# A change to a kernel

A Trainium2 kernel in raw Bass. Each change is traced through the code before it is run; then its result is given, and at the end why.

## The inputs

From the reference program:

~~~python
kernel_name = 'mk_xattn_ffn_d1_seqx_r4_22b2cf'
~~~

The reference program's inputs, by name, type and shape:

~~~text
x: float32 [16, 256, 256]
ctx_1024: float32 [16, 120, 256]
L0_xattn_Wq: float32 [256, 256]
L0_xattn_bq: float32 [256]
L0_xattn_Wk: float32 [256, 256]
L0_xattn_bk: float32 [256]
L0_xattn_Wv: float32 [256, 256]
L0_xattn_bv: float32 [256]
L0_ffn_Wr: float32 [8, 256]
L0_ffn_br: float32 [8]
L0_ffn_W1: float32 [8, 1024, 256]
L0_ffn_b1: float32 [8, 1024]
L0_ffn_W2: float32 [8, 256, 1024]
L0_ffn_b2: float32 [8, 256]
L0_ffn_ln_w: float32 [256]
L0_ffn_ln_b: float32 [256]
~~~

## The kernel

This version passes the check below. Parts that the changes do not touch are left out, as marked.

~~~python
from contextlib import ExitStack
import concourse.bass as bass
from concourse import mybir
F32 = mybir.dt.float32
F16 = mybir.dt.float16
BF16 = mybir.dt.bfloat16
I32 = mybir.dt.int32
U32 = mybir.dt.uint32
ALU = mybir.AluOpType
ACT = mybir.ActivationFunctionType
AX = mybir.AxisListType
P = 128
EPS_LN = 1e-5
EPS_FFN = 1e-12
W_SCALE = 64.0
def at_least(eng, sem, n):
    if not (isinstance(n, int) and n <= 0):
        eng.wait_ge(sem, n)
def alone(eng, sem, n, tally):
    if not (isinstance(n, int) and n <= 0):
        eng.wait_ge(sem, n)
        eng.sem_inc(tally, 1)
def build(nc, x, ctx_in, Wq, bq, Wk, bk, Wv, bv, Wr, br, W1, b1, W2, b2, ln_w, ln_b, out):
    NB, SQ, D = x.shape
    SK = ctx_in.shape[1]
    E, FF, _ = W1.shape
    KD = D // P
    KF = FF // P
    TJ = SQ // P
    NT = NB * TJ
    TOK = NB * SQ
    TOPK = 2
    TB = 2
    BT = TB * P
    FULL = TOPK * TOK // BT
    SHORT = E - 1
    BLOCKS = FULL + SHORT
    PER_EXPERT = TOK // P
    FIRST = 4
    PAIR_OF = E * PER_EXPERT // TB
    FAR = 1 << 20
    NOWHERE = 99
    OPEN = E * (BT - 1) + SHORT * P
    ON_TIME = 8
    ON_TIME_AT = 11
    UNITS = E * PER_EXPERT + E * TB
    SCALE = float(D) ** -0.5
    assert KD == 2 and TJ == 2 and NB == 2 * E and FULL % 4 == 0 and SHORT % 2 == 1 and SK <= P
    SEATS = E * PER_EXPERT
    tokens_dram = nc.dram_tensor("tokens_dram", (TOK, D + E), F32).ap()
    sums_dram = nc.dram_tensor("sums_dram", (TOK + UNITS * P, D), F32).ap()
# ... lines 52 to 58 left out
    with ExitStack() as stack:
        def sb(name, shape, dt=F32):
            return stack.enter_context(nc.sbuf_tensor(name, shape, dt))
        def sem(name):
            return stack.enter_context(nc.semaphore(name))
        def sem2(name):
            return [sem(f"{name}{i}") for i in range(2)]
        WE = KF * D
# ... lines 67 to 73 left out
        before = sb("before", [P, P], BF16)
# ... lines 75 to 111 left out
        def piece(rows, cols):
            cut[0] += cols
            return work[0:rows, cut[0] - cols:cut[0]]
# ... lines 115 to 153 left out
        n_odd, reach, full_c, odd_c, held, key_c, rank, over, moved, at_f, at_o, at, at_b, both = (
            work[:, 480 + 2 * i:481 + 2 * i] for i in range(14))
# ... lines 156 to 181 left out
        PAIRS = (NB - ON_TIME) // 2
        PT = 2 * TJ
# ... lines 184 to 187 left out
        bank = [stack.enter_context(nc.psum_tensor(f"bank{i}", [P, 512], F32)) for i in range(8)]
# ... lines 189 to 205 left out
        HB = len(f_h)
        SETTLED = (FIRST + SHORT + 1) // 2
# ... lines 208 to 210 left out
        def tiles(m, p):
            return 1 if isinstance(m, int) and FIRST <= 2 * m + p < FIRST + SHORT else TB
        def landed(m, p):
            if isinstance(m, int):
                return 16 * sum(tiles(i, p) for i in range(m))
            return 16 * TB * m - 16 * len([j for j in range(FIRST, FIRST + SHORT) if j % 2 == p])
        def quarters(j, q):
            return min(HB, 2 * q + 2) if isinstance(j, int) and j == FIRST + SHORT else q + 1
        consts_pool = sem("consts_pool")
        pool_self = sem("pool_self")
# ... lines 221 to 229 left out
        dve_self = sem("dve_self")
# ... lines 231 to 256 left out
        hot_ready = sem("hot_ready")
        seats_mm = sem("seats_mm")
        seats_ready = sem("seats_ready")
        spare_ready = sem("spare_ready")
# ... lines 261 to 314 left out
        N_SMALL = 6
        PEEL = 8
        GROUPS = 3
        LATE = 4
        SLOTS = (1, 3)
        TOPS = 4
        SLOTTED = 5
        def group_of(t, project, i):
            if project is not None and i < GROUPS:
                m, p = project
                return GROUPS * (2 * m + p) + i, (i + p) % 2, p, p, m, i, i == 0
            if not isinstance(t, int) or t <= NB:
                return None
            if t > NB + 4:
# ... lines 329 to 333 left out
            return GROUPS * NB + 4 * r + i, i % 2, r % 2, r // 2, 4 * (r % 2) + i, GROUPS, i == 0
        def late_groups(do, first, end):
            for n in range(first, end):
                do(NB + 5 + n // 4, None, n % 4)
        def steps(eng, step, last):
            def one(m, u):
                back = []
                for d in range(8):
                    t = 2 * m + u
                    inside = not isinstance(t, int) or 0 <= t - d < NB
                    back.append((m - (d + 1 - u) // 2, (u + d) % 2) if inside else None)
                step(2 * m + u, u, *back)
            for t in range(PEEL):
                one(t // 2, t % 2)
            with eng.Fori(PEEL // 2, NB // 2) as m:
                one(m, 0)
                one(m, 1)
            for t in range(NB, NB + last):
                one(t // 2, t % 2)
        @block.sync
        def _(sp):
            def load_rows_in(m, p):
                b = 2 * m + p
                at_least(sp, x_loaded[p], 16 * m)
                sp.dma_start(x1[:, bass.ds(b, 1), :, :].rearrange("p a j d -> p (a j) d"), x_v[:, bass.ds(b, 1), :, :].rearrange("p a j d -> p (a j) d")).then_inc(x_loaded[p], 16)
                at_least(sp, ctxt_mm, b - 1)
                sp.dma_start(ctx_sb[p][0:SK, :], ctx_v[:, bass.ds(b, 1), :].rearrange("p a d -> p (a d)")).then_inc(ctx_loaded[p], 16)
            def load_weights(m, p):
                b = 2 * m + p
                at_least(sp, w_mm, GROUPS * (b - 1))
                if p:
                    dst = stage[1][:, :].rearrange("p (k f) -> p k f", k=KD)[:, :, 0:GROUPS * 2 * P]
                    src = w2_v[:, bass.ds(m, 1), :, 0:GROUPS * 2 * P]
                else:
                    dst = stage[0][:, 0:GROUPS * 2 * D].rearrange("p (c d) -> p c d", d=D)
                    src = w1_v[:, bass.ds(m, 1), 0:GROUPS * 2, :]
                sp.dma_start(dst, src.rearrange("p a c d -> p (a c) d")).then_inc(w_loaded[p], 16)
            def load_late(r):
                sp.wait_ge(w_mm, GROUPS * (NB - 1) if r == 0 else GROUPS * NB + 4 * (r - 1))
                e = slice(4 * (r % 2), 4 * (r % 2) + 4)
                if r < 2:
                    dst = stage[r % 2][:, :].rearrange("p (e c d) -> p e c d", e=4, d=D)
                    src = w1_v[:, e, GROUPS * 2:, :]
                else:
                    dst = stage[r % 2][:, :].rearrange("p (e k f) -> p e k f", e=4, k=KD)
                    src = w2_v[:, e, :, GROUPS * 2 * P:]
                for a in range(4):
                    ins = sp.dma_start(dst[:, a], src[:, a]).then_inc(w_loaded[r % 2], 16)
# ... lines 382 to 394 left out
            def store_gates(m, p):
                b = 2 * m + p
                sp.wait_ge(gated, b + 1)
                sp.dma_start(tok_v[:, bass.ds(b, 1), :, D:].rearrange("p a j e -> p (a j) e"), cw[p][:, :, :]).then_inc(cw_stored[p], 16)
            def step(t, u, measure, project, attend, renorm, route, publish, after, keep):
                ahead = measure is not None and not (isinstance(t, int) and t < 2)
                if ahead:
                    load_rows_in(*measure)
                if isinstance(t, int) and t in (NB, NB + 1, NB + 3):
                    load_late((NB, NB + 1, NB + 3).index(t))
                if route is not None:
# ... lines 406 to 418 left out
            def load_b2(j):
                e = sp.value_load(eid[0:1, j:j + 1], min_val=0, max_val=E - 1)
                at_least(sp, y_ready, j - 1)
                sp.dma_start(b2_now[j % 2], b2[bass.ds(e, 1), :].rearrange("a d -> (a d)").partition_broadcast(P)).then_inc(b2_loaded[j % 2], 16)
            def load_early(i):
                sp.wait_ge(scattered[0], landed(ON_TIME_AT + i, 0))
                sp.wait_ge(scattered[1], landed(ON_TIME_AT + i - 1, 1))
                at_least(sp, early_done, i - 1)
                sp.dma_start(z_now[i % 2], sums_v[:, i, :, :]).then_inc(early_loaded[i % 2], 16)
            def store_early(i):
                sp.wait_ge(early_done, i + 1)
                sp.dma_start(out_v[:, i, :, :], x1[:, i, :, :]).then_inc(stored, 16)
# ... lines 431 to 454 left out
        def _(pool):
# ... lines 456 to 491 left out
            def then_self(ins):
                tick[0] += 1
                ins.then_inc(pool_self, 1)
                pool.wait_ge(pool_self, tick[0])
            def norm(count, mean, var, nmu, ve, half, scale, shift, eps, ready):
                nc.gpsimd.tensor_scalar(nmu, mean, -1.0, None, ALU.mult)
                nc.gpsimd.tensor_scalar(ve, var, eps, None, ALU.add).then_inc(norm_self, 1)
                pool.wait_ge(norm_self, 2 * count + 1)
                nc.gpsimd.tensor_tensor(scale, ve, half, ALU.pow).then_inc(norm_self, 1)
                pool.wait_ge(norm_self, 2 * count + 2)
                nc.gpsimd.tensor_tensor(shift, nmu, scale, ALU.mult).then_inc(ready, 1)
            def step(t, u, measure, project, attend, renorm, route, publish, after, keep):
                if measure is not None or renorm is not None:
                    w = slice(0 if measure is not None else 1, 2 if renorm is not None else 1)
                    at_least(pool, xn_ready, min(t - 1, NB) if isinstance(t, int) else t - 1)
                    at_least(pool, xn2_ready, t - 4)
                    alone(pool, stats_ready, t + 1, tally_pool)
# ... lines 509 to 549 left out
            def give(m, p):
# ... lines 551 to 558 left out
                for t in range(tb):
                    if isinstance(m, int) and j == BLOCKS - 1 and t > 0:
                        alone(pool, y_ready, j + 1 + t, tally_pool)
                    nc.gpsimd.indirect_dma_start(
# ... lines 563 to 570 left out
            def norm_early(i):
                pool.wait_ge(early_stats, i + 1)
                nc.gpsimd.tensor_scalar(nmu[0][:, 0, :], mv[0][:, 0, :, 0], -1.0, None, ALU.mult)
                nc.gpsimd.tensor_scalar(ve[0][:, 0, :], mv[0][:, 0, :, 1], EPS_FFN, None, ALU.add).then_inc(early_norm, 1)
                pool.wait_ge(early_norm, 2 * i + 1)
                nc.gpsimd.tensor_tensor(rn[0][:, 0, 0, :], ve[0][:, 0, :], minus_half[:, 0, :], ALU.pow).then_inc(early_norm, 1)
                pool.wait_ge(early_norm, 2 * i + 2)
                nc.gpsimd.tensor_tensor(rn[0][:, 0, 1, :], nmu[0][:, 0, :], rn[0][:, 0, 0, :], ALU.mult).then_inc(early_rn, 1)
            def weigh_early(i):
                pool.wait_ge(early_zn, i + 1)
                nc.gpsimd.tensor_tensor(z_now[i % 2], z_now[i % 2], lnw_bc[:, :].unsqueeze(1).to_broadcast([P, TJ, D]),
                                        ALU.mult).then_inc(early_zw, 1)
# ... lines 583 to 585 left out
            def blocks_of(m, i=None):
                fetch(m + 1, 1)
                if i is not None:
                    norm_early(i)
                give(m, 0)
                if not isinstance(m, int) or 2 * (m + 2) < BLOCKS:
                    fetch(m + 2, 0)
                if i is not None:
                    weigh_early(i)
                give(m, 1)
# ... lines 596 to 607 left out
            def norm_pair(q):
                pool.wait_ge(stats3, q + 1)
                nc.gpsimd.tensor_scalar(nmu3[:, q, :], mv3[:, q, :, 0], -1.0, None, ALU.mult)
                nc.gpsimd.tensor_scalar(ve3[:, q, :], mv3[:, q, :, 1], EPS_FFN, None, ALU.add).then_inc(norm3_self, 1)
                pool.wait_ge(norm3_self, 2 * q + 1)
                nc.gpsimd.tensor_tensor(scale3[:, q, :], ve3[:, q, :],
                                        minus_half[:, :, :].rearrange("p w j -> p (w j)"), ALU.pow).then_inc(norm3_self, 1)
                pool.wait_ge(norm3_self, 2 * q + 2)
                nc.gpsimd.tensor_tensor(shift3[:, q, :], nmu3[:, q, :], scale3[:, q, :], ALU.mult).then_inc(rn3_ready, 1)
            def finish(b):
                pool.wait_ge(zw_ready, b - ON_TIME + 1)
                nc.gpsimd.tensor_tensor(z_all[:, b, :, :], z_all[:, b, :, :], x1[:, b, :, :], ALU.add).then_inc(o_ready, 1)
# ... lines 620 to 628 left out
        def _(pe):
# ... lines 630 to 659 left out
            def transpose_group(t, project, i):
                if group_of(t, project, i) is None:
                    return
                n, w, p, second_w, e, g, starts = group_of(t, project, i)
                if starts:
                    pe.wait_ge(w_loaded[p], 16 * (e + 1) if project is not None else 16 * (E + 4 * (second_w + 1)))
                at_least(pe, wlo_ready, n - 1)
                for q in range(4):
                    c, k = q // 2, q % 2
                    if project is not None:
                        c += 2 * g
                        col = k * FF + c * P if second_w else c * D + k * P
                    else:
                        col = (e % 4) * 4 * P + (k * 2 * P + c * P if second_w else c * D + k * P)
                    ins = nc.tensor.transpose(b_w[w][:, q * P:(q + 1) * P], stage[p][:, col:col + P], ident[:, :])
                ins.then_inc(w_mm, 1)
            def turned(out, src, count):
                for k in range(KD):
                    for j in range(TJ):
                        ins = nc.tensor.transpose(out[:, k, j * P:(j + 1) * P], src[:, j, k * P:(k + 1) * P], ident[:, :])
                ins.then_inc(count, 1)
            def step(t, u, measure, project, attend, renorm, route, publish, after, keep):
                if attend is not None:
                    ma, pa = attend
                    a = 2 * ma + pa
                    pe.wait_ge(xnt_ready, a + 1)
                    pe.wait_ge(kt_ready, a + 1)
                    pe.wait_ge(v_ready, a + 1)
                    at_least(pe, pt_ready, a)
                    for j in range(TJ):
                        for k in range(KD):
                            ins = nc.tensor.matmul(b_s[:, j, :], xnt[:, k, j * P:(j + 1) * P], kt[:, k, :],
                                                   start=(k == 0), stop=(k == KD - 1))
                    ins.then_inc(s_mm, 1)
                if project is not None:
                    m, p = project
                    b = 2 * m + p
                    pe.wait_ge(ctx_loaded[p], 16 * (m + 1))
                    at_least(pe, kt_ready, b)
                    for k in range(KD):
                        ins = nc.tensor.transpose(b_ctxt[:, k, :], ctx_sb[p][0:SK, k * P:(k + 1) * P], ident[0:SK, 0:SK])
                    ins.then_inc(ctxt_mm, 1)
                transpose_group(t, project, 0)
                if route is not None:
                    mr, pr = route
                    r = 2 * mr + pr
                    pe.wait_ge(xn2_ready, r + 1)
                    pe.wait_ge(xnt_ready, min(t - 1, NB) if isinstance(t, int) else t - 1)
                    turned(b_x, xn2[pr], x2t_mm)
                if project is not None:
                    pe.wait_ge(ctxt_ready, b + 1)
                    at_least(pe, v_ready, b)
                    at_least(pe, top_self, TOPS * (b - 4) + 1 if not isinstance(b, int) or b > 3 else 0)
                    for k in range(KD):
                        ins = nc.tensor.matmul(b_v, ctxt[:, k, :], wvt[:, k, :], start=(k == 0), stop=(k == KD - 1))
                    ins.then_inc(v_mm, 1)
                if publish is not None:
                    mk, pk = publish
                    k2 = 2 * mk + pk
                    first = isinstance(k2, int) and k2 == 0
                    pe.wait_ge(chosen_ready, k2 + 1)
                    nc.tensor.matmul(b_rank[:, 0, :], before[:, :], chosen[:, 0, :], start=first, stop=True, skip_group_check=True)
                    nc.tensor.matmul(b_rank[:, 1, :], ones_bf[:, :], chosen[:, 0, :], start=False, stop=True, skip_group_check=True)
                    nc.tensor.matmul(b_rank[:, 1, :], before[:, :], chosen[:, 1, :], start=False, stop=True,
                                     skip_group_check=True).then_inc(rank_mm, 1)
                if project is not None:
                    pe.wait_ge(xn_ready, b + 1)
                    at_least(pe, xn2t_ready, b - 2)
                    turned(b_x, xn[p], xt_mm)
                if project is not None:
                    for c in range(KD):
                        for k in range(KD):
                            ins = nc.tensor.matmul(b_kt[:, c, :], mt[:, k, c * P:(c + 1) * P], ctxt[:, k, :],
                                                   start=(k == 0), stop=(k == KD - 1))
                    ins.then_inc(k_mm, 1)
                if publish is not None:
                    pe.wait_ge(slot_self, SLOTTED * k2 + 1)
                    nc.tensor.matmul(b_rank[:, 0, :], upto[:, :], chosen[:, 0, :], start=False, stop=True, skip_group_check=True)
                    nc.tensor.matmul(b_rank[:, 0, :], ones_bf[:, :], chosen[:, 1, :], start=False, stop=True, skip_group_check=True)
                    nc.tensor.matmul(b_rank[:, 1, :], upto[:, :], chosen[:, 1, :], start=False, stop=True,
                                     skip_group_check=True).then_inc(rank_kept, 1)
                if attend is not None:
                    pe.wait_ge(exp_ready, a + 1)
                    for j in range(TJ):
                        ins = nc.tensor.transpose(b_pt[:, j, :], probs[:, j, :], ident[:, :])
                    ins.then_inc(pt_mm, 1)
                transpose_group(t, project, 1)
                if route is not None:
                    pe.wait_ge(xn2t_ready, r + 1)
                    at_least(pe, v_ready, b + 1 if project is not None else NB)
                    for j in range(TJ):
                        for k in range(KD):
                            ins = nc.tensor.matmul(b_lg[:, j, :], xn2t[:, k, j * P:(j + 1) * P], wrt[:, k, :],
                                                   start=(k == 0), stop=(k == KD - 1))
                    ins.then_inc(lg_mm, 1)
                if attend is not None:
                    pe.wait_ge(pt_ready, a + 1)
                    at_least(pe, x1_ready, a)
                    for j in range(TJ):
                        ins = nc.tensor.matmul(b_o[:, j, :], pt[:, j, :], v_sb[pa], start=True, stop=True)
                    ins.then_inc(o_mm, 1)
                transpose_group(t, project, 2)
                if publish is not None:
                    pe.wait_ge(hot_ready, k2 + 1)
                    for i in range(TJ * TOPK):
                        ins = nc.tensor.matmul(b_seats, hot_row[i], hot_unit[i], start=False, stop=True,
                                               skip_group_check=True)
                    ins.then_inc(seats_mm, 1)
                transpose_group(t, project, 3)
            steps(pe, step, 5)
            late_groups(transpose_group, 0, 2)
            pe.wait_ge(table_ready, 1)
            nc.tensor.matmul(t_marks[:, 0:2], before[:, :], marks, start=True, stop=True)
            nc.tensor.matmul(t_marks[:, 2:4], ones_bf[:, :], marks, start=True, stop=True).then_inc(table_mm, 1)
            pe.wait_ge(table_ready, 2)
            nc.tensor.matmul(t_keys, first_seat[:, :], code_h.rearrange("p (i t) -> p i t", t=TB)[:, :, 0],
                             start=True, stop=True).then_inc(table_mm, 1)
            pe.wait_ge(table_ready, 3)
            nc.tensor.matmul(t_list, unit_code[:, 0:1], hot_at[0], start=True, stop=False)
            nc.tensor.matmul(t_list, unit_code[:, 1:2], hot_at[1], start=False, stop=True).then_inc(table_mm, 1)
            late_groups(transpose_group, 2, 4)
            pe.wait_ge(blocks_ready, 1)
            def turn(m, p):
                j = 2 * m + p
                pe.wait_ge(gathered[p], landed(m + 1, p))
                at_least(pe, xlo_ready, j)
                for k in range(KD):
                    for t in range(tiles(m, p)):
                        ins = nc.tensor.transpose(f_x[:, k, t * P:(t + 1) * P], xg[p][:, t, k * P:(k + 1) * P], ident[:, :])
                ins.then_inc(xg_mm, 1)
            def weights_at(m, p):
                return pe.value_load(woff[0:1, bass.ds(2 * m + p, 1)], min_val=0, max_val=(E - 1) * WE)
            def up(m, p, at, after, beside=None):
                j = 2 * m + p
                bt = tiles(m, p) * P
                pe.wait_ge(xlo_ready, j + 1)
                for c in range(KF):
                    q = c // 2
                    dst = f_h[q][:, (c % 2) * bt:(c % 2 + 1) * bt]
                    if c % 2 == 0:
                        at_least(pe, gelu_ready, HB * (j - 1) + q + 1)
                    if c == KF - 3:
                        later = weights_at(*after)
                    for k in range(KD):
                        col = bass.ds(at + (c * D + k * P), P)
                        nc.tensor.matmul(dst, w1hi[:, col], xhi[:, k, 0:bt], start=(k == 0), stop=False)
                        nc.tensor.matmul(dst, w1hi[:, col], xlo[:, k, 0:bt], start=False, stop=False)
                        ins = nc.tensor.matmul(dst, w1lo[:, col], xhi[:, k, 0:bt], start=False, stop=(k == KD - 1))
                    if c % 2 == 1:
                        ins.then_inc(h_mm, 1)
                        if beside is not None:
                            beside(c // 2)
                return later
            def down(m, p, at, after=None, turned=None):
                j = 2 * m + p
                later = None
                at_least(pe, y_self, j)
                for c in range(KF):
                    if c == KF // 2 and turned is not None:
                        turn(*turned)
                    if c % 2 == 0:
                        pe.wait_ge(split_ready, HB * j + c // 2 + 1)
                    if c == KF - 3 and after is not None:
                        later = weights_at(*after)
                    col = bass.ds(at + c * D, D)
                    for t in range(tiles(m, p)):
                        h = slice((c * tiles(m, p) + t) * P, (c * tiles(m, p) + t + 1) * P)
                        nc.tensor.matmul(f_y[t], hhi[:, h], w2hi[:, col], start=(c == 0), stop=False)
                        nc.tensor.matmul(f_y[t], hhi[:, h], w2lo[:, col], start=False, stop=False)
                        ins = nc.tensor.matmul(f_y[t], hlo[:, h], w2hi[:, col], start=False, stop=(c == KF - 1))
                    if c % 2 == 1:
                        ins.then_inc(y_mm, 1)
                return later
            def pair(m):
                at = up(m, 1, weights_at(m, 1), (m, 0))
                at = down(m, 0, at, (m + 1, 0), turned=(m + 1, 0))
                at = up(m + 1, 0, at, (m, 1))
                down(m, 1, at, turned=(m + 1, 1))
            LAST = BLOCKS // 2 - 1
            turn(0, 0)
            pe.wait_ge(wlo_ready, GROUPS * NB + 4 * LATE - 8)
            up(0, 0, weights_at(0, 0), (0, 1), beside=lambda q: late_groups(transpose_group, 4 + q, 5 + q))
            turn(0, 1)
            pe.wait_ge(wlo_ready, GROUPS * NB + 4 * LATE)
            for m in range(SETTLED):
                pair(m)
            with pe.Fori(SETTLED, LAST) as m:
                pair(m)
            at = up(LAST, 1, weights_at(LAST, 1), (LAST, 0))
            at = down(LAST, 0, at, (LAST + 1, 0), turned=(LAST + 1, 0))
            at = up(LAST + 1, 0, at, (LAST, 1))
            down(LAST, 1, at)
            at = weights_at(LAST + 1, 0)
            j = BLOCKS - 1
            pe.wait_ge(y_self, j)
            pe.wait_ge(split_ready, HB * BLOCKS)
            for t in range(TB):
                for c in range(KF):
                    col = bass.ds(at + c * D, D)
                    h = slice((c * TB + t) * P, (c * TB + t + 1) * P)
                    nc.tensor.matmul(f_y[t], hhi[:, h], w2hi[:, col], start=(c == 0), stop=False)
                    nc.tensor.matmul(f_y[t], hhi[:, h], w2lo[:, col], start=False, stop=False)
                    ins = nc.tensor.matmul(f_y[t], hlo[:, h], w2hi[:, col], start=False, stop=(c == KF - 1))
                ins.then_inc(y_mm, HB // TB)
        @block.scalar
        def _(act):
            act.wait_ge(setup_mm, 2)
            for c in range(KD):
                ins = nc.scalar.copy(wvt[:, c, :], bank[2 + c][:, 0:D])
            ins.then_inc(setup_ev, 1)
            act.wait_ge(setup_mm, 3)
            nc.scalar.copy(wrt[:, :, :], bank[4][:, 0:KD * E].rearrange("p (k e) -> p k e", k=KD))
            nc.scalar.copy(b1t[:, :], bank[4][:, 64:64 + E * KF]).then_inc(setup_ev, 1)
            act.wait_ge(setup_mm, 5)
            nc.scalar.copy(key_fold[:, :], bank[5][:, 0:2])
            nc.scalar.copy(c_col[:, :], bank[5][:, 4:5]).then_inc(setup_ev, 1)
            act.wait_ge(setup_ev, 3)
            for c in range(KD):
                nc.scalar.activation(mt[:, c, :], bank[c][:, 0:D], ACT.Identity, bias=key_fold[:, c:c + 1])
            nc.scalar.activation(g_col[:, :], bank[5][:, 2:4], ACT.Identity, bias=c_col[:, 0:1]).then_inc(setup_ev, 2)
            act.wait_ge(setup_ev, 5)
            def high_part(t, project, i):
                if group_of(t, project, i) is None:
                    return
                n, w, p, second_w, e, g, starts = group_of(t, project, i)
                act.wait_ge(w_mm, n + 1)
                dst = w2hi if second_w else w1hi
                nc.scalar.activation(dst[:, bass.ds(e * WE + g * 512, 512)], b_w[w], ACT.Copy,
                                     scale=W_SCALE).then_inc(whi_ready, 1)
            def normalised(out, batch, u, which, done):
                for j in range(TJ):
                    ins = nc.scalar.activation(out[:, j, :], x1[:, bass.ds(batch, 1), j, :].rearrange("p a d -> p (a d)"),
                                               ACT.Identity, bias=rn[u][:, which, 1, j:j + 1], scale=rn[u][:, which, 0, j:j + 1])
                ins.then_inc(done, 1)
# ... lines 894 to 943 left out
            steps(act, step, 5)
            late_groups(high_part, 0, 2)
            nc.scalar.activation(c_col[:, :], c_col[:, :], ACT.Gelu)
            late_groups(high_part, 2, 4)
            def x_high(m, p):
                j = 2 * m + p
                act.wait_ge(xg_mm, j + 1)
                at_least(act, h_mm, HB * j)
                bt = tiles(m, p) * P
                nc.scalar.copy(xhi[:, :, 0:bt], f_x[:, :, 0:bt]).then_inc(xhi_ready, 1)
            def gelu(m, p, q):
                j = 2 * m + p
                act.wait_ge(h_mm, HB * j + q + 1)
                if q == 0:
                    act.wait_ge(b1_staged, j + 1)
                at_least(act, split_ready, HB * (j - 1) + quarters(j, q))
                bt = tiles(m, p) * P
                for c in (2 * q, 2 * q + 1):
                    ins = nc.scalar.activation(h32[:, c * bt:(c + 1) * bt], f_h[q][:, (c % 2) * bt:(c % 2 + 1) * bt],
                                               ACT.Gelu, bias=b1s[p][:, c:c + 1], scale=1.0 / W_SCALE)
                ins.then_inc(gelu_ready, 1)
            def ahead(m1, p1, m2, p2):
                for q in range(HB):
                    gelu(m1, p1, q)
                x_high(m2, p2)
            def normal_early(i):
                act.wait_ge(early_rn, i + 1)
                for j in range(TJ):
                    ins = nc.scalar.activation(z_now[i % 2][:, j, :], z_now[i % 2][:, j, :], ACT.Identity,
                                               bias=rn[0][:, 0, 1, j:j + 1], scale=rn[0][:, 0, 0, j:j + 1])
                ins.then_inc(early_zn, 1)
            x_high(0, 0)
            for q in range(HB):
                gelu(0, 0, q)
                late_groups(high_part, 4 + q, 5 + q)
            x_high(0, 1)
            for m in range(SETTLED):
# ... lines 981 to 994 left out
            def normal(b):
                q = (b - ON_TIME) // 2
                act.wait_ge(rn3_ready, q + 1)
                for j in range(TJ):
                    i = TJ * (b % 2) + j
                    ins = nc.scalar.activation(bank[b - ON_TIME][:, j * D:(j + 1) * D], z_all[:, b, j, :], ACT.Identity,
                                               bias=shift3[:, q, i:i + 1], scale=scale3[:, q, i:i + 1])
                ins.then_inc(zn_ready, 1)
            def store(b):
                if b < NB - 1:
                    act.wait_ge(o_ready, b - ON_TIME + 1)
                else:
                    act.wait_ge(last_done, 1)
                act.dma_start(out_v[:, b, :, :], z_all[:, b, :, :]).then_inc(stored, 16)
# ... lines 1009 to 1015 left out
        def _(dve):
            tick = [0]
            def chain(ins):
                tick[0] += 1
                ins.then_inc(dve_self, 1)
                dve.wait_ge(dve_self, tick[0])
# ... lines 1022 to 1026 left out
            nc.vector.tensor_copy(bq_rep, bqk[:, 0, :].unsqueeze(2).to_broadcast([P, KD, P])).then_inc(bq_spread, 1)
            def low_part(t, project, i):
                if group_of(t, project, i) is None:
                    return
                n, w, p, second_w, e, g, starts = group_of(t, project, i)
                dve.wait_ge(whi_ready, n + 1)
                hi, lo = (w2hi, w2lo) if second_w else (w1hi, w1lo)
                col = bass.ds(e * WE + g * 512, 512)
                nc.vector.scalar_tensor_tensor(out=lo[:, col], in0=b_w[w], scalar=W_SCALE, in1=hi[:, col],
                                               op0=ALU.mult, op1=ALU.subtract).then_inc(wlo_ready, 1)
            def rows_of(batch, j):
                return x1[:, bass.ds(batch, 1), j, :].rearrange("p a d -> p (a d)")
            def step(t, u, measure, project, attend, renorm, route, publish, after, keep):
                m, p = project or (0, 0)
                ma, pa = attend or (0, 0)
                mr, pr = route or (0, 0)
                mk, pk = publish or (0, 0)
                b, a, r, k = 2 * m + p, 2 * ma + pa, 2 * mr + pr, 2 * mk + pk
                if attend is not None:
                    dve.wait_ge(s_mm, a + 1)
                    nc.vector.tensor_reduce(top[:, :], b_s, AX.X, ALU.max).then_inc(max_self, 1)
                if attend is not None:
                    dve.wait_ge(max_self, 2 * a + 1)
                    nc.vector.tensor_scalar(neg[:, :], top[:, :], -SCALE, None, ALU.mult).then_inc(max_ready, 1)
                measured = [(w, 2 * z[0] + z[1]) for w, z in enumerate((measure, renorm)) if z is not None]
                if measured:
                    at_least(dve, rn_ready, t - 1)
                    if measure is not None:
                        alone(dve, x_loaded[measure[1]], 16 * (measure[0] + 1), tally_dve)
                    if renorm is not None:
                        alone(dve, x1_ready, t - 2, tally_dve)
                    for w, n in measured:
                        for j in range(TJ):
                            ins = nc.vector.bn_stats(st[u][:, w, j, :], rows_of(n, j))
                    ins.then_inc(stats_self, 1)
                if publish is not None:
                    dve.wait_ge(rank_mm, k + 1)
                    nc.vector.tensor_tensor(slot_e[:, :, :], b_rank, slot0[:, :].unsqueeze(1).to_broadcast([P, TJ, E]), ALU.add).then_inc(slot_self, 1)
                    dve.wait_ge(slot_self, SLOTTED * k + 1)
                    for j in range(TJ):
                        ins = nc.vector.tensor_tensor(prod[:, j, :, :], oh[pk][:, j, :, :],
                                                      slot_e[:, j, :].unsqueeze(1).to_broadcast([P, TOPK, E]), ALU.mult)
                        ins.then_inc(slot_self, 1)
                if measured:
                    alone(dve, stats_self, t + 1, tally_dve)
                    for w, n in measured:
                        for j in range(TJ):
                            ins = nc.vector.bn_aggr(mv[u][:, w, j, :], st[u][:, w, j, :])
                    ins.then_inc(stats_ready, 1)
                if publish is not None:
                    dve.wait_ge(slot_self, SLOTTED * k + 3)
                    with nc.allow_low_precision(reason="whole numbers below 2**16"):
                        nc.vector.tensor_reduce(slots[:, :], prod[:, :, :, :].rearrange("p j k e -> p (j k) e"), AX.X, ALU.add).then_inc(slot_self, 1)
                low_part(t, project, 0)
                if publish is not None:
                    dve.wait_ge(slot_self, SLOTTED * k + 4)
                    nc.vector.tensor_scalar(seat_row[:, :], slots[:, :], P - 1, None, ALU.bitwise_and)
                    nc.vector.tensor_scalar(seat_unit[:, :], slots[:, :], P.bit_length() - 1, None, ALU.arith_shift_right).then_inc(slot_self, 1)
                if project is not None:
                    dve.wait_ge(v_mm, b + 1)
                    nc.vector.tensor_tensor(v_sb[p], b_v, bv_bc[0:SK, :], ALU.add).then_inc(v_ready, 1)
                if publish is not None:
                    at_least(dve, seats_mm, k)
                    dve.wait_ge(slot_self, SLOTTED * k + 5)
                    for i in range(TJ * TOPK):
                        nc.vector.tensor_scalar(hot_row[i], seat_iota[:, 0:P], seat_row[:, i:i + 1], None, ALU.is_equal)
                        ins = nc.vector.tensor_scalar(hot_unit[i], seat_iota[:, :], seat_unit[:, i:i + 1],
                                                      codes[:, bass.ds(TJ * k + i // TOPK, 1)], ALU.is_equal, ALU.mult)
                    ins.then_inc(hot_ready, 1)
                if attend is not None:
                    dve.wait_ge(exp_ready, a + 1)
                    nc.vector.reciprocal(rinv[:, :], psum_p[:, :]).then_inc(max_self, 1)
                if route is not None:
                    dve.wait_ge(lg_mm, r + 1)
                    nc.vector.tensor_tensor(lg[:, :, :], b_lg, br_bc[:, :].unsqueeze(1).to_broadcast([P, TJ, E]), ALU.add).then_inc(top_self, 1)
                low_part(t, project, 1)
                if route is not None:
                    alone(dve, top_self, TOPS * r + 1, tally_dve)
                    alone(dve, gated, r - 1, tally_dve)
                    for j in range(TJ):
                        ins = nc.vector.max(mx[pr][:, j, :], lg[:, j, :])
                    ins.then_inc(top_self, 1)
                if attend is not None:
                    dve.wait_ge(o_mm, a + 1)
                    dve.wait_ge(max_self, 2 * a + 2)
                    for j in range(TJ):
                        ins = nc.vector.scalar_tensor_tensor(out=rows_of(a, j), in0=b_o[:, j, :], scalar=rinv[:, j:j + 1],
                                                             in1=rows_of(a, j), op0=ALU.mult, op1=ALU.add)
                    ins.then_inc(x1_ready, 1)
                if route is not None:
                    alone(dve, top_self, TOPS * r + 2, tally_dve)
                    for j in range(TJ):
                        ins = nc.vector.max_index(ix[:, j, :], mx[pr][:, j, :], lg[:, j, :])
                    ins.then_inc(top_self, 1)
                low_part(t, project, 2)
                if route is not None:
                    dve.wait_ge(top_self, TOPS * r + 3)
                    for j in range(TJ):
                        ins = nc.vector.tensor_tensor(oh[pr][:, j, :, :],
                                                      iota8[:, :].unsqueeze(1).to_broadcast([P, TOPK, E]),
                                                      ix[:, j, 0:TOPK].unsqueeze(2).to_broadcast([P, TOPK, E]), ALU.is_equal)
                    ins.then_inc(top_self, 1)
                if route is not None:
                    dve.wait_ge(top_self, TOPS * r + 4)
                    at_least(dve, rank_kept, r)
                    nc.vector.tensor_tensor(chosen[:, :, :], oh[pr][:, :, 0, :], oh[pr][:, :, 1, :], ALU.add).then_inc(chosen_ready, 1)
                low_part(t, project, 3)
            steps(dve, step, 5)
            dve.wait_ge(rank_kept, NB)
            nc.vector.tensor_copy(cnt, b_rank[:, 0, :])
            chain(nc.vector.tensor_scalar(units_i, b_rank[:, 0, :], float(P - 1), None, ALU.add))
            chain(nc.vector.tensor_scalar(odd_i, units_i, P, None, ALU.bitwise_and))
            chain(nc.vector.tensor_copy(odd, odd_i))
            chain(nc.vector.tensor_reduce(n_odd, odd, AX.X, ALU.add))
            chain(nc.vector.tensor_scalar(n_odd, n_odd, float(P * E), float(P), ALU.is_equal, ALU.mult))
            chain(nc.vector.tensor_tensor(cnt[:, E - 1:E], cnt[:, E - 1:E], n_odd, ALU.add))
            nc.vector.tensor_tensor(mine, cnt, slot0[:, :], ALU.add)
            chain(nc.vector.tensor_tensor(full_r.rearrange("p (e u) -> p e u", e=E), cnt.unsqueeze(2).to_broadcast([P, E, PER_EXPERT // TB]),
                                          half_full[:, :].unsqueeze(1).to_broadcast([P, E, PER_EXPERT // TB]), ALU.is_gt))
            nc.vector.scalar_tensor_tensor(out=key_a, in0=full_r, scalar=-float(FAR), in1=pair_key[:, :], op0=ALU.mult, op1=ALU.add)
            chain(nc.vector.tensor_tensor(mine, mine, own[:, :], ALU.mult))
            chain(nc.vector.tensor_reduce(reach, mine, AX.X, ALU.add))
            nc.vector.tensor_scalar(full_c, reach, pair_start[:, 0:1], float(P), ALU.subtract, ALU.is_gt)
            chain(nc.vector.tensor_scalar(held, reach, pair_start[:, 0:1], 0.0, ALU.subtract, ALU.is_gt))
            nc.vector.tensor_tensor(odd_c, held, full_c, ALU.subtract)
            nc.vector.tensor_copy(marks[:, 1:2], full_c)
            nc.vector.tensor_tensor(marks[:, 0:1], held, full_c, ALU.subtract).then_inc(table_ready, 1)
            dve.wait_ge(seats_mm, NB)
            nc.vector.tensor_copy(code_h, b_seats).then_inc(table_ready, 1)
            dve.wait_ge(table_ready, 2)
            nc.vector.memset(token_f[:, SEATS:], float(TOK // 2 - 1))
            chain(nc.vector.tensor_scalar(token_f[:, 0:SEATS], code_h, 0.0, float(TOK // 2 - 1), ALU.is_lt, ALU.add))
            dve.wait_ge(table_mm, 2)
            chain(nc.vector.scalar_tensor_tensor(out=key_r, in0=t_keys, scalar=float(PAIR_OF), in1=key_a, op0=ALU.mult, op1=ALU.add))
            chain(nc.vector.tensor_tensor(diag, key_r, ident[:, :], ALU.mult))
            chain(nc.vector.tensor_reduce(key_c, diag, AX.X, ALU.add))
            chain(nc.vector.tensor_scalar(less, key_r, key_c, None, ALU.is_lt))
            nc.vector.tensor_tensor(token_f[:, 0:SEATS], token_f[:, 0:SEATS], code_h, ALU.add)
            chain(nc.vector.tensor_reduce(rank, less, AX.X, ALU.add))
            nc.vector.tensor_scalar(over, rank, float(FULL), full_c, ALU.is_ge, ALU.mult)
            chain(nc.vector.scalar_tensor_tensor(out=moved, in0=rank, scalar=-float(FULL), in1=t_marks[:, 2:3], op0=ALU.add, op1=ALU.add))
            nc.vector.tensor_scalar(at_o, t_marks[:, 0:1], float(FULL - NOWHERE), odd_c, ALU.add, ALU.mult)
            chain(nc.vector.scalar_tensor_tensor(out=at_f, in0=over, scalar=moved, in1=rank, op0=ALU.mult, op1=ALU.add))
            chain(nc.vector.tensor_scalar(at_f, at_f, -float(NOWHERE), full_c, ALU.add, ALU.mult))
            chain(nc.vector.tensor_tensor(at, at_f, at_o, ALU.add))
            nc.vector.tensor_scalar(hot_at[0], list_at[:, :], at, None, ALU.is_equal)
            chain(nc.vector.tensor_scalar(at_b, at, 1.0, over, ALU.add, ALU.mult))
            nc.vector.tensor_scalar(hot_at[1], list_at[:, :], at_b, None, ALU.is_equal).then_inc(table_ready, 1)
            nc.vector.tensor_copy(seat_token, token_f).then_inc(seats_ready, 1)
            dve.wait_ge(table_mm, 3)
            nc.vector.tensor_scalar(row[:, :], t_list, float(SEATS), None, ALU.add)
            chain(nc.vector.tensor_scalar(unit_i, t_list, float(SEATS), None, ALU.add))
            chain(nc.vector.tensor_scalar(e_i, unit_i, PER_EXPERT.bit_length() - 1, None, ALU.arith_shift_right))
            chain(nc.vector.tensor_scalar(eid[0:1, :], e_i, float(E - 1), None, ALU.min))
            nc.vector.tensor_scalar(woff[:, :], eid[0:1, :], float(WE), None, ALU.mult).then_inc(blocks_ready, 1)
            dve.wait_ge(spare_ready, 1)
            chain(nc.vector.scalar_tensor_tensor(out=spare_f[:, 0:SEATS], in0=code_h, scalar=0.0, in1=spare_f[:, 0:SEATS],
                                                 op0=ALU.is_equal, op1=ALU.mult))
            nc.vector.tensor_tensor(seat_target, token_f, spare_f, ALU.add).then_inc(seats_ready, 1)
            late_groups(low_part, 0, 4)
            def x_low(m, p):
                j = 2 * m + p
                dve.wait_ge(xhi_ready, j + 1)
                bt = tiles(m, p) * P
                nc.vector.tensor_tensor(xlo[:, :, 0:bt], f_x[:, :, 0:bt], xhi[:, :, 0:bt], ALU.subtract).then_inc(xlo_ready, 1)
            def split(m, p, parts=range(HB)):
                j = 2 * m + p
                bt = tiles(m, p) * P
                for q in parts:
                    s = slice(q * 2 * bt, (q + 1) * 2 * bt)
                    dve.wait_ge(gelu_ready, HB * j + q + 1)
                    at_least(dve, y_mm, HB * (j - 1) + quarters(j, q))
                    nc.vector.tensor_copy(hhi[:, s], h32[:, s]).then_inc(hhi_ready, 1)
                    dve.wait_ge(hhi_ready, HB * j + q + 1)
                    nc.vector.tensor_tensor(hlo[:, s], h32[:, s], hhi[:, s], ALU.subtract).then_inc(split_ready, 1)
            def y_out(m, p):
                j = 2 * m + p
                dve.wait_ge(b2_loaded[p], 16 * (m + 1))
                dve.wait_ge(y_mm, HB * (j + 1))
                at_least(dve, scattered[p], landed(m, p))
                for t in range(tiles(m, p)):
                    ins = nc.vector.scalar_tensor_tensor(out=y_sb[p][:, t, :], in0=f_y[t], scalar=1.0 / W_SCALE,
                                                         in1=b2_now[p], op0=ALU.mult, op1=ALU.add)
                ins.then_inc(y_self, 1)
                dve.wait_ge(y_self, j + 1)
                for t in range(tiles(m, p)):
                    ins = nc.vector.tensor_scalar(y_sb[p][:, t, :], y_sb[p][:, t, :], gate_now[p][:, t:t + 1], None, ALU.mult)
                ins.then_inc(y_ready, 1)
                if tiles(m, p) == TB:
                    f, half = (m, p) if isinstance(m, int) and j < FIRST else (m - SHORT // 2 - 1 + p, 1 - p)
                    nc.vector.tensor_tensor(x1[:, bass.ds(f, 1), half, :].rearrange("p a d -> p (a d)"),
                                            x1[:, bass.ds(f, 1), half, :].rearrange("p a d -> p (a d)"), lnb_bc[:, :], ALU.add)
                if not (isinstance(m, int) and 2 * (m + 1) + p >= BLOCKS):
                    keep_gate(m + 1, p)
            def keep_gate(m, p):
                j = 2 * m + p
                e = dve.value_load(eid[0:1, bass.ds(j, 1)], min_val=0, max_val=E - 1)
                dve.wait_ge(gathered[p], landed(m + 1, p))
                dve.wait_ge(y_ready, j - 1) if not (isinstance(j, int) and j < 2) else None
                nc.vector.tensor_copy(gate_now[p][:, 0:tiles(m, p)],
                                      xg[p][:, 0:tiles(m, p), bass.ds(D + e, 1)].rearrange("p t a -> p (t a)")).then_inc(gate_kept, 1)
            def ahead(m1, p1, m2, p2):
                split(m1, p1, range(HB // 2))
                x_low(m2, p2)
                split(m1, p1, range(HB // 2, HB))
            def measure_early(i):
                dve.wait_ge(early_loaded[i % 2], 16 * (i // 2 + 1))
                for j in range(TJ):
                    ins = nc.vector.bn_stats(st[0][:, 0, j, :], z_now[i % 2][:, j, :])
                ins.then_inc(early_self, 1)
                dve.wait_ge(early_self, i + 1)
                for j in range(TJ):
                    ins = nc.vector.bn_aggr(mv[0][:, 0, j, :], st[0][:, 0, j, :])
                ins.then_inc(early_stats, 1)
            def finish_early(i):
                dve.wait_ge(early_zw, i + 1)
                nc.vector.tensor_tensor(x1[:, i, :, :], x1[:, i, :, :], z_now[i % 2], ALU.add).then_inc(early_done, 1)
            def blocks_of(m, i=None):
                ahead(m, 1, m + 1, 0)
                if i is not None:
                    measure_early(i)
                y_out(m, 0)
                if not isinstance(m, int) or 2 * (m + 1) + 1 < BLOCKS:
                    ahead(m + 1, 0, m + 1, 1)
                else:
                    split(m + 1, 0)
                if i is not None:
                    finish_early(i)
                y_out(m, 1)
            x_low(0, 0)
            keep_gate(0, 0)
            late_groups(low_part, 4, 8)
            x_low(0, 1)
            keep_gate(0, 1)
            split(0, 0)
            dve.wait_ge(late_loaded, 32)
            for m in range(SETTLED):
                blocks_of(m)
            with dve.Fori(SETTLED, ON_TIME_AT) as m:
                blocks_of(m)
            for m in range(ON_TIME_AT, BLOCKS // 2):
                blocks_of(m, m - ON_TIME_AT)
            last = BLOCKS - 1
            dve.wait_ge(b2_loaded[0], 16 * (last // 2 + 1))
            dve.wait_ge(scattered[0], landed(last // 2, 0))
            for t in range(TB):
                dve.wait_ge(y_mm, HB * last + HB // TB * (t + 1))
                nc.vector.scalar_tensor_tensor(out=y_sb[0][:, t, :], in0=f_y[t], scalar=1.0 / W_SCALE,
                                               in1=b2_now[0], op0=ALU.mult, op1=ALU.add).then_inc(y_self, 1)
                dve.wait_ge(y_self, last + t + 1)
                nc.vector.tensor_scalar(y_sb[0][:, t, :], y_sb[0][:, t, :], gate_now[0][:, t:t + 1], None, ALU.mult).then_inc(y_ready, 1)
            f = FULL - 1
            nc.vector.tensor_tensor(x1[:, f // 2, f % 2, :], x1[:, f // 2, f % 2, :], lnb_bc[:, :], ALU.add)
            def measure_z(q):
                for b in (ON_TIME + 2 * q, ON_TIME + 2 * q + 1):
                    dve.wait_ge(sums_loaded[b % 4], 16 * ((b - ON_TIME) // 4 + 1))
                    for j in range(TJ):
                        ins = nc.vector.bn_stats(st3[:, q, TJ * (b % 2) + j, :], z_all[:, b, j, :])
                ins.then_inc(z_self, 1)
                dve.wait_ge(z_self, q + 1)
                for i in range(PT):
                    ins = nc.vector.bn_aggr(mv3[:, q, i, :], st3[:, q, i, :])
                ins.then_inc(stats3, 1)
            def weigh(b):
                dve.wait_ge(zn_ready, b - ON_TIME + 1)
                nc.vector.tensor_tensor(z_all[:, b, :, :], bank[b - ON_TIME][:, :].rearrange("p (j d) -> p j d", j=TJ),
                                        lnw_bc[:, :].unsqueeze(1).to_broadcast([P, TJ, D]), ALU.mult).then_inc(zw_ready, 1)
# ... lines 1294 to 1303 left out
_INS = ['x', 'ctx_1024', 'L0_xattn_Wq', 'L0_xattn_bq', 'L0_xattn_Wk', 'L0_xattn_bk', 'L0_xattn_Wv', 'L0_xattn_bv',
        'L0_ffn_Wr', 'L0_ffn_br', 'L0_ffn_W1', 'L0_ffn_b1', 'L0_ffn_W2', 'L0_ffn_b2', 'L0_ffn_ln_w', 'L0_ffn_ln_b']
_OUTS = [((16, 256, 256), 'float32')]
def kernel(**inputs):
# ... lines 1308 to 1313 left out
    for name in _INS:
        a = _np.ascontiguousarray(inputs[name])
        arrays[f"in_{name}_dram"] = a
        args.append(nc.dram_tensor(f"in_{name}_dram", a.shape, _mybir.dt.from_np(a.dtype), kind="ExternalInput").ap())
    for i, (shape, dtype) in enumerate(_OUTS):
        dt = _mybir.dt.from_np(_np.dtype(dtype))
        args.append(nc.dram_tensor(f"out_{i}_dram", shape, dt, kind="ExternalOutput").ap())
# ... lines 1321 to 1325 left out
~~~

## The check

Each version is built for the chip and then run in the instruction-level simulator with its race detector on. The run must end, and the outputs must be finite and agree with the reference within bounds. A version can fail by a data race, a semaphore race, a deadlock, NaN or inf, wrong values, a read of memory that it has not written, or a refusal by the build. The simulator fills memory that was never written with NaN and refuses most reads of bytes that still belong to an earlier tile.

## Change 1, to the kernel above

~~~diff
--- before.py
+++ after.py
@@ -767,7 +767,7 @@
                     ins.then_inc(seats_mm, 1)
                 transpose_group(t, project, 3)
             steps(pe, step, 5)
-            late_groups(transpose_group, 0, 2)
+            late_groups(transpose_group, 0, 1)
             pe.wait_ge(table_ready, 1)
             nc.tensor.matmul(t_marks[:, 0:2], before[:, :], marks, start=True, stop=True)
             nc.tensor.matmul(t_marks[:, 2:4], ones_bf[:, :], marks, start=True, stop=True).then_inc(table_mm, 1)
@@ -777,7 +777,7 @@
             pe.wait_ge(table_ready, 3)
             nc.tensor.matmul(t_list, unit_code[:, 0:1], hot_at[0], start=True, stop=False)
             nc.tensor.matmul(t_list, unit_code[:, 1:2], hot_at[1], start=False, stop=True).then_inc(table_mm, 1)
-            late_groups(transpose_group, 2, 4)
+            late_groups(transpose_group, 1, 4)
             pe.wait_ge(blocks_ready, 1)
             def turn(m, p):
                 j = 2 * m + p
@@ -1130,9 +1130,11 @@
                     dve.wait_ge(top_self, TOPS * r + 4)
                     at_least(dve, rank_kept, r)
                     nc.vector.tensor_tensor(chosen[:, :, :], oh[pr][:, :, 0, :], oh[pr][:, :, 1, :], ALU.add).then_inc(chosen_ready, 1)
-                low_part(t, project, 3)
+                if not isinstance(t, int) or t < NB + 4:
+                    low_part(t, project, 3)
             steps(dve, step, 5)
             dve.wait_ge(rank_kept, NB)
+            dve.wait_ge(seats_mm, NB)
             nc.vector.tensor_copy(cnt, b_rank[:, 0, :])
             chain(nc.vector.tensor_scalar(units_i, b_rank[:, 0, :], float(P - 1), None, ALU.add))
             chain(nc.vector.tensor_scalar(odd_i, units_i, P, None, ALU.bitwise_and))
@@ -1151,7 +1153,6 @@
             nc.vector.tensor_tensor(odd_c, held, full_c, ALU.subtract)
             nc.vector.tensor_copy(marks[:, 1:2], full_c)
             nc.vector.tensor_tensor(marks[:, 0:1], held, full_c, ALU.subtract).then_inc(table_ready, 1)
-            dve.wait_ge(seats_mm, NB)
             nc.vector.tensor_copy(code_h, b_seats).then_inc(table_ready, 1)
             dve.wait_ge(table_ready, 2)
             nc.vector.memset(token_f[:, SEATS:], float(TOK // 2 - 1))
@@ -1183,6 +1184,7 @@
             chain(nc.vector.scalar_tensor_tensor(out=spare_f[:, 0:SEATS], in0=code_h, scalar=0.0, in1=spare_f[:, 0:SEATS],
                                                  op0=ALU.is_equal, op1=ALU.mult))
             nc.vector.tensor_tensor(seat_target, token_f, spare_f, ALU.add).then_inc(seats_ready, 1)
+            low_part(NB + 4, None, 3)
             late_groups(low_part, 0, 4)
             def x_low(m, p):
                 j = 2 * m + p
~~~

### Trace

1. Hunks, in order.
 - PE: `late_groups(transpose_group, 0, 1)` replaces `(0, 2)` after the steps, so one late transpose (`b_w`, `stage`, `w_mm`) moves behind the three table matmuls.
 - PE: `late_groups(transpose_group, 1, 4)` picks it up.
 - DVE: `low_part(t, project, 3)` is skipped at t = NB+4.
 - DVE: `wait_ge(seats_mm, NB)` moves from before `code_h` to before `cnt`.
 - DVE: `low_part(NB + 4, None, 3)` is added after `seat_target` (reads `b_w`, hi; writes lo; increments `wlo_ready`).

2. Numbering. NB = 16, GROUPS = 3, so 48 groups come from projects. The body of `group_of` for t > NB is partly left out. `SLOTS = (1, 3)`, `late_groups` over 0..7 and the final `wlo_ready` of 48 + 16 fit together only if steps 17..20 carry two groups each (n = 48..55) and the late calls carry 56..63. Step 20, slot 1 is n = 54 in `b_w[0]`; slot 3 is n = 55 in `b_w[1]`; late 0 is n = 56 in `b_w[0]`; late 1 is n = 57 in `b_w[1]`.

3. Could the PE stall before the table? Transpose n waits `wlo_ready >= n - 1`. For n = 55 that is 54, and for n = 56 it is 55. Low parts 0..54 give 55, the last from `low_part(t, project, 1)` at step 20, which is still in place. That low part needs `whi_ready` 55, hence ACT after `w_mm` 55, and the PE issues n = 54 before the `hot_ready` wait. Both transposes go. Transpose n = 57 would need 56, which now comes after `table_mm` 3, and it sits after the third table matmul. No cycle here.

4. DVE chain with numbers: `rank_kept` 16, then `seats_mm` 16. The PE reaches the seat matmuls of step 20 once `hot_ready` is 16, and DVE issues that increment earlier in the same step. Then `table_ready` 1, 2, 3 alternate with `table_mm` 2, 3 with no `wlo_ready` between them. `spare_ready` is incremented in a left-out part, and its wait keeps its place before the late low parts.

5. ACT runs `late_groups(high_part, 0, 2)`: n = 57 waits `w_mm >= 58`, now met only after the table. Does the table need ACT? The printed DVE waits there are `seats_mm`, `table_mm`, `table_ready` and `spare_ready`; the first three are incremented by PE or DVE. ACT merely idles.

6. Tail: `low_part(NB + 4, None, 3)` waits `whi_ready >= 56`; ACT did n = 55 and 56 without the table. `wlo_ready` becomes 56, and the PE writes `b_w[1]` with n = 57. Low part 56 needs `whi_ready` 57, available. Transpose 58 needs 57 and transpose 59 needs 58; DVE's `late_groups(low_part, 0, 4)` supplies them one by one. The later wait for 48 + 16 - 8 = 56 is met, and the last one for 64 ends after low parts 4..7.

7. Is `b_w[1]` overwritten while unread? n = 57 waits 56, which is exactly the moved low part, and that itself waited for ACT's n = 55 reading. Closed by `at_least(pe, wlo_ready, n - 1)`.

8. The bank conflict on `b_rank`. The seat matmuls use `start=False` and only the first rank matmul uses `start=first`, which suggests `b_rank` and `b_seats` share a bank (layout left out). Previously DVE's slot 3 low part waited for ACT, which waited for a PE transpose behind the seat matmuls; that kept the read of `b_rank` away from them. The removed low part takes this ordering along. The Trainium skill, on PSUM bank collisions, says a TensorE write and a VectorE read in one bank and quadrant collide even at disjoint columns. The moved `dve.wait_ge(seats_mm, NB)` stands before `tensor_copy(cnt, b_rank...)`, and the increment is on the last seat matmul, so the order is restored directly. `code_h` still comes after it.

9. Do `t_marks`, `t_keys` or `t_list` hit `b_w`? Each `b_w` fills 512 fp32 columns, a whole bank. The old order already kept late groups pending in both while the table matmuls ran with `start=True`, so aliasing would have destroyed them. DVE no longer waits for ACT's n = 55 before writing `work`, but it has seen `whi_ready` 55. Attend, renorm and route are all None at step 20, so little ACT work remains there; those ACT lines are left out.

10. The moved low part writes its own 512 columns of lo with the same arguments. Its first reader is `up(0, 0)`, behind the wait for 56. `t < NB + 4` is guarded by `isinstance` for the loop variable. Operands are as before: one PSUM input, one SBUF input. SP's last stage load depends on `w_mm`; its exact wait follows `load_late` and is met at 56.

11. Forecast: every count closes and no fault was found. The riskiest access is `cnt` from `b_rank` beside the seat matmuls, closed by `dve.wait_ge(seats_mm, NB)`. The residual risk is in the left-out layout and Pool lines. The version should pass.

Verdict before the run: it passes the check (chance of passing: 90 in 100).

### Result

The version passed the check. It also gave the right result on a Trainium2 chip.

## Why change 1 passed

A near version failed with a data race:

~~~text
PsumBankConflict: PSUM bank conflict (core 0): PE WRITE(bank7) and the earlier DVE READ(bank7) both use PSUM bank 7, partitions 0-31, and nothing orders them: the earlier instruction is DVE instruction #637 and engine PE is only synchronized with DVE instructions through #634.
Prior Instruction I-12098 : DVE TensorScalarPtr out=[dt.int32@work_set+320:[[2112, 128], [1, 8]]] in=[dt.float32@bank7_set+256:[[512, 128], [1, 8]], 127] op0=AluOpType.add reverse0=False op1=AluOpType.bypass reverse1=False apply_transpose=False is_tensor_scalar_addr=False is_scalar_tensor_tensor=False is_tensor_tensor_scan=False negate_second_output=False  update:S[dve_self]++1
[cut]
~~~

From that version to this one:

~~~diff
--- before.py
+++ after.py
@@ -1135,4 +1135,5 @@
             steps(dve, step, 5)
             dve.wait_ge(rank_kept, NB)
+            dve.wait_ge(seats_mm, NB)
             nc.vector.tensor_copy(cnt, b_rank[:, 0, :])
             chain(nc.vector.tensor_scalar(units_i, b_rank[:, 0, :], float(P - 1), None, ALU.add))
@@ -1153,5 +1154,4 @@
             nc.vector.tensor_copy(marks[:, 1:2], full_c)
             nc.vector.tensor_tensor(marks[:, 0:1], held, full_c, ALU.subtract).then_inc(table_ready, 1)
-            dve.wait_ge(seats_mm, NB)
             nc.vector.tensor_copy(code_h, b_seats).then_inc(table_ready, 1)
             dve.wait_ge(table_ready, 2)
~~~

The easiest place to break is the table start on DVE. `b_rank` is read by `cnt` and `units_i` while the PE may still be issuing the step-20 seat matmuls into `b_seats`.

`rank_kept` 16 is incremented before those matmuls, so it does not cover them. The passing kernel was protected indirectly: `low_part(t, project, 3)` waited for `whi_ready`. ACT in turn waited for `w_mm` from a transpose issued behind the seat matmuls. Skipping that low part removes the chain. `dve.wait_ge(seats_mm, NB)` before `cnt` restores the order directly, since `seats_mm` is incremented on the last seat matmul.

The near version had that wait only before `code_h`. Its message names the `units_i` read (int32 out, `op0=AluOpType.add`, `bank7_set+256`) against a PE write of bank 7. The PE was synchronized with DVE only through #634, likely the `hot_ready` instruction. The message does not print the PE instruction; a seat matmul is likely.

The rule is in the message, and the PSUM page says it too: two engines on one bank and quadrant need an order, even at different addresses.

The moved transpose does not deadlock: n = 57 needs `wlo_ready` 56, which the moved low part gives, and no table wait needs that count.

The trace in hindsight. Step 8 decided it: it found the lost ordering and the wait that replaces it.

Step 5 is incomplete: "the printed DVE waits there are `seats_mm`, `table_mm`, `table_ready` and `spare_ready`". `rank_kept` and the `dve_self` waits inside `chain` also stand there. PE and DVE increment those two, so its conclusion holds.

Steps 1 and 3 count three table matmuls. The code issues five there, with three increments of `table_mm`; the order they argue from is unchanged.

Step 2 inferred the two late groups per step, since the lines of `group_of` that would show them are left out. Step 8 guessed the bank layout; the message places `b_rank` in bank 7, and `b_seats` there remains likely. Step 9 closed the `b_w` aliasing by the old order, and its remark on little ACT work rests on left-out lines.

The result settles these doubts for the simulated run. The correct chip output was reported separately. The near version on a chip: not run.

To carry over. When a low-part step whose wait chain ran through ACT and the PE is moved away, check whether it was the only thing ordering a later DVE read of a PSUM bank after the PE's matmuls into that bank, at whatever columns.
